# Sub-bucket tile table, its register loads, and the PE/DVE schedule of the fused build and first-layer loop

A Trainium2 kernel in raw Bass, reviewed for correctness before it was run.

## The reference

~~~python
import numpy as np
import jax
import jax.numpy as jnp
def _softmax(x, axis=-1):
    return jax.nn.softmax(x, axis=axis)
def _gelu(x):
    return jax.nn.gelu(x, approximate=True)
def _silu(x):
    return jax.nn.silu(x)
def _sigmoid(x):
    return jax.nn.sigmoid(x)
def _layernorm(x, axis=-1, eps=1e-05):
    m = jnp.mean(x, axis=axis, keepdims=True)
    v = jnp.var(x, axis=axis, keepdims=True)
    return (x - m) / jnp.sqrt(v + eps)
def _scatter_add(tgt, idx, src, axis=0):
    return tgt.at[idx].add(src)
def _segment_sum(src, seg, n):
    return jax.ops.segment_sum(src, seg, n)
kernel_name = 'mk_gnn_preln_d2_gnn_r8_1e7563'
def setup_inputs(seed: int=0):
    np.random.seed(seed)
    _w = jnp.asarray
    def _rec_inputs():
        import jax
        import jax.numpy as jnp
        _gk = jax.random.key(seed)
        x = -0.000202 + 1 * jax.random.normal(jax.random.fold_in(_gk, 1), (12500, 64), jnp.float32)
        src = jax.random.randint(jax.random.fold_in(_gk, 2), (200000,), 0, 12500, jnp.int32)
        dst = jnp.minimum((12500 * jax.random.uniform(jax.random.fold_in(_gk, 3), (200000,)) ** 2.0).astype(jnp.int32), 99999)
        _o = jnp.argsort(dst, stable=True)
        src = src[_o]
        dst = dst[_o]
        edge_attr_50 = jax.random.uniform(jax.random.fold_in(_gk, 12), (200000, 50), jnp.float32, 0.0, 1)
        return (x, src, dst, edge_attr_50)
    x, src, dst, edge_attr_50 = _rec_inputs()
    def _L0_gnn_setup():
        import jax, jax.numpy as jnp
        import numpy as np
        N = 12500
        E = 200000
        D_IN, D_H, D_OUT = (64, 64, 64)
        def _gcn_conv(x, W, b, src, dst, norm):
            h = x @ W
            msg = h[src] * norm[:, None]
            out = jax.ops.segment_sum(msg, dst, num_segments=N)
            return out + b
        key = jax.random.key(seed)
        ks = jax.random.split(key, 8)
        node_embed = jax.random.normal(ks[0], (N, D_IN), dtype=jnp.float32)
        message_edge = jax.random.randint(ks[1], (2, E), 0, N, dtype=jnp.int32)
        s = 0.05
        W1 = jax.random.normal(ks[2], (D_IN, D_H), dtype=jnp.float32) * s
        b1 = jnp.zeros((D_H,), dtype=jnp.float32)
        W2 = jax.random.normal(ks[3], (D_H, D_H), dtype=jnp.float32) * s
        b2 = jnp.zeros((D_H,), dtype=jnp.float32)
        W3 = jax.random.normal(ks[4], (D_H, D_OUT), dtype=jnp.float32) * s
        b3 = jnp.zeros((D_OUT,), dtype=jnp.float32)
        return {'node_embed': node_embed, 'message_edge': message_edge, 'W1': W1, 'b1': b1, 'W2': W2, 'b2': b2, 'W3': W3, 'b3': b3}
    _L0_gnn_all = _L0_gnn_setup()
    _L0_gnn_in = {k: v for k, v in _L0_gnn_all.items() if k in ('W1', 'b1', 'W2', 'b2', 'W3', 'b3')}
    del _L0_gnn_all
    def _L1_gnn_setup():
        import jax, jax.numpy as jnp
        import numpy as np
        N_NODES = 12500
        N_EDGES = 200000
        D_IN = 64
        D_RADIAL = 50
        D_HIDDEN = 64
        D_OUT = 64
        key = jax.random.key(seed)
        ks = jax.random.split(key, 10)
        x = jax.random.normal(ks[0], (N_NODES, D_IN), dtype=jnp.float32)
        edge_basis = jax.random.uniform(ks[1], (N_EDGES, D_RADIAL), dtype=jnp.float32)
        src = jax.random.randint(ks[2], (N_EDGES,), 0, N_NODES, dtype=jnp.int32)
        dst = jax.random.randint(ks[3], (N_EDGES,), 0, N_NODES, dtype=jnp.int32)
        def lin(k, fan_in, fan_out):
            k1, k2 = jax.random.split(k)
            bound = 1.0 / np.sqrt(fan_in)
            W = jax.random.uniform(k1, (fan_out, fan_in), minval=-bound, maxval=bound, dtype=jnp.float32)
            b = jax.random.uniform(k2, (fan_out,), minval=-bound, maxval=bound, dtype=jnp.float32)
            return (W, b)
        W_pre, b_pre = lin(ks[4], D_IN, D_HIDDEN)
        W_rad, b_rad = lin(ks[5], D_RADIAL, D_HIDDEN)
        W_post, b_post = lin(ks[6], D_HIDDEN, D_OUT)
        return {'x': x, 'edge_basis': edge_basis, 'src': src, 'dst': dst, 'W_pre': W_pre, 'b_pre': b_pre, 'W_rad': W_rad, 'b_rad': b_rad, 'W_post': W_post, 'b_post': b_post}
    _L1_gnn_all = _L1_gnn_setup()
    _L1_gnn_in = {k: v for k, v in _L1_gnn_all.items() if k in ('W_pre', 'b_pre', 'W_rad', 'b_rad', 'W_post', 'b_post')}
    del _L1_gnn_all
    return {'x': x, 'src': src, 'dst': dst, 'edge_attr_50': edge_attr_50, 'L0_gnn_W1': _L0_gnn_in['W1'], 'L0_gnn_b1': _L0_gnn_in['b1'], 'L0_gnn_W2': _L0_gnn_in['W2'], 'L0_gnn_b2': _L0_gnn_in['b2'], 'L0_gnn_W3': _L0_gnn_in['W3'], 'L0_gnn_b3': _L0_gnn_in['b3'], 'L1_gnn_W_pre': _L1_gnn_in['W_pre'], 'L1_gnn_b_pre': _L1_gnn_in['b_pre'], 'L1_gnn_W_rad': _L1_gnn_in['W_rad'], 'L1_gnn_b_rad': _L1_gnn_in['b_rad'], 'L1_gnn_W_post': _L1_gnn_in['W_post'], 'L1_gnn_b_post': _L1_gnn_in['b_post']}
def reference(x, src, dst, edge_attr_50, L0_gnn_W1, L0_gnn_b1, L0_gnn_W2, L0_gnn_b2, L0_gnn_W3, L0_gnn_b3, L1_gnn_W_pre, L1_gnn_b_pre, L1_gnn_W_rad, L1_gnn_b_rad, L1_gnn_W_post, L1_gnn_b_post):
    import jax
    import jax.numpy as jnp
    def _L0_gnn_ref(node_embed, message_edge, W1, b1, W2, b2, W3, b3):
        import jax, jax.numpy as jnp
        import numpy as np
        N = 12500
        E = 200000
        D_IN, D_H, D_OUT = (64, 64, 64)
        def _gcn_conv(x, W, b, src, dst, norm):
            h = x @ W
            msg = h[src] * norm[:, None]
            out = jax.ops.segment_sum(msg, dst, num_segments=N)
            return out + b
        loop = jnp.arange(N, dtype=message_edge.dtype)
        src = jnp.concatenate([message_edge[0], loop])
        dst = jnp.concatenate([message_edge[1], loop])
        deg = jax.ops.segment_sum(jnp.ones_like(dst, dtype=jnp.float32), dst, num_segments=N)
        dinv = jnp.where(deg > 0, jax.lax.rsqrt(deg), 0.0)
        norm = dinv[src] * dinv[dst]
        x = jax.nn.relu(_gcn_conv(node_embed, W1, b1, src, dst, norm))
        x = jax.nn.relu(_gcn_conv(x, W2, b2, src, dst, norm))
        return _gcn_conv(x, W3, b3, src, dst, norm)
    def _L1_gnn_ref(x, edge_basis, src, dst, W_pre, b_pre, W_rad, b_rad, W_post, b_post):
        import jax, jax.numpy as jnp
        import numpy as np
        N_NODES = 12500
        N_EDGES = 200000
        D_IN = 64
        D_RADIAL = 50
        D_HIDDEN = 64
        D_OUT = 64
        hv = x @ W_pre.T + b_pre
        filt = edge_basis @ W_rad.T + b_rad
        msg = hv[src] * filt
        h = jax.ops.segment_sum(msg, dst, num_segments=N_NODES)
        return jax.nn.silu(h @ W_post.T + b_post)
    edge_index = jnp.stack([src, dst])
    h = jnp.maximum(_layernorm(x, axis=-1), 0.0)
    x = x + _L0_gnn_ref(h, edge_index, L0_gnn_W1, L0_gnn_b1, L0_gnn_W2, L0_gnn_b2, L0_gnn_W3, L0_gnn_b3)
    h = jnp.maximum(_layernorm(x, axis=-1), 0.0)
    x = x + _L1_gnn_ref(h, edge_attr_50, src, dst, L1_gnn_W_pre, L1_gnn_b_pre, L1_gnn_W_rad, L1_gnn_b_rad, L1_gnn_W_post, L1_gnn_b_post)
    return x
_drawn_inputs = setup_inputs
def setup_inputs(seed=0):
    import zlib
    import numpy as np
    out = dict(_drawn_inputs(seed))
    spreads = {'L0_gnn_b1': (0.0, 0.8), 'L0_gnn_b2': (0.0, 0.298), 'L0_gnn_b3': (0.0, 0.1)}
    factors = {'L0_gnn_W1': 3.163, 'L0_gnn_W2': 3.169}
    for name, (base, spread) in spreads.items():
        noise = np.random.default_rng([zlib.crc32(name.encode()), seed]).standard_normal(out[name].shape)
        drawn = base * np.exp(spread * noise) if base else spread * noise
        out[name] = jnp.asarray(drawn.astype(out[name].dtype))
    for name, factor in factors.items():
        out[name] = (out[name] * factor).astype(out[name].dtype)
    return out
~~~

## The kernel before

This version passed the check below.

Parts that the change does not touch are left out, as marked.

~~~python
from contextlib import ExitStack, nullcontext
import concourse.bass as bass
import numpy as np
from concourse import mybir
F32 = mybir.dt.float32
BF16 = mybir.dt.bfloat16
F16 = mybir.dt.float16
F8 = mybir.dt.float8e4
I32 = mybir.dt.int32
ALU = mybir.AluOpType
ACT = mybir.ActivationFunctionType
AX = mybir.AxisListType
REDUCE = bass.bass_isa.ReduceOp
P = 128
NODES, EDGES, D, RADIAL = 12500, 200000, 64, 50
WINDOWS = -(-NODES // P)
LAST = NODES - (WINDOWS - 1) * P
PAD_NODES = WINDOWS * P
SPAN = 160
MORE = 128
SUMS = PAD_NODES + SPAN
BLOCK_TILES = 8
BLOCK = BLOCK_TILES * P
BLOCKS = -(-EDGES // BLOCK)
TILES = BLOCKS * BLOCK_TILES
SLOTS = 4
ROUNDS = BLOCKS // SLOTS
ROUND_TILES = SLOTS * BLOCK_TILES
GATHERED = 16 * BLOCK_TILES
GROUP = 7
GROUPS = WINDOWS // GROUP
HEAD = 50
HEAD_NODES = HEAD * P
PAIRS = HEAD // 2
SUB = 8
SETS = 4
STRIDE = 1024
TURNS = P // SUB
SUBS = HEAD * P // SUB
JOINT = SUB * WINDOWS
MAIN = 2
EXTRA = 1
UNIT = 16
GCN_LAYERS = 3
PASSES = GCN_LAYERS + 1
EPS = 1e-5
assert BLOCKS % SLOTS == 0 and SUB * WINDOWS <= STRIDE and (P // SUB) % SETS == 0 and WINDOWS % GROUP == 0 and GROUPS % 2 == 0 and HEAD % 2 == 0
def PROJECT(p):
    return 2 * p
def COLLECT(p):
    return 2 * p + 1
POST = 2 * GCN_LAYERS + 1
def gnn_program(nc, x, src, dst, radial, W1, b1, W2, b2, W3, b3, W_pre, b_pre, W_rad, b_rad, W_post, b_post, out):
    ctx = ExitStack()
    with ctx:
        def sbuf(name, shape, dt=F32):
            return ctx.enter_context(nc.sbuf_tensor(name, shape, dt))
        def sem(name):
            return ctx.enter_context(nc.semaphore(name))
        def cut(buffer, at, n):
            return buffer[:, at:at + n]
        table = nc.dram_tensor("table", (PAD_NODES, D), F32, kind="Internal").ap()
        table_pw = table.rearrange("(p w) f -> p w f", w=WINDOWS)
        counts = nc.dram_tensor("counts", (HEAD, P, WINDOWS * P // 4), F32, kind="Internal").ap()
        row_i = sbuf("row_i", [P, TILES], I32)
        dst_rel = sbuf("dst_rel", [P, TILES])
        row_stage = sbuf("row_stage", [P, ROUND_TILES], I32)
        node = sbuf("node", [P, WINDOWS, D])
        sumT = sbuf("sumT", [P, SUMS])
# ... lines 70 to 121 left out
        dst_hi = sumT[:, TILES:2 * TILES].bitcast(I32)
        sub_count = sumT[0:1, 0:SUBS]
        sub_end = sumT[0:1, SUBS:2 * SUBS]
        sub_tmp = sumT[0:1, 2 * SUBS:3 * SUBS]
        sub_i = sumT[0:1, 3 * SUBS:4 * SUBS].bitcast(I32)
        tmp = sbuf("tmp", [P, GROUP, D])
        base_f = tmp[:, :, :].rearrange("p w f -> p (w f)")[0:1, 0:BLOCKS]
        iota_i = tmp[:, :, :].rearrange("p w f -> p (w f)").bitcast(I32)
        iota = sbuf("iota", [P, SPAN])
        iota16 = sbuf("iota16", [P, SPAN], BF16)
        ident = sbuf("ident", [P, P])
        both_halves = sbuf("both_halves", [P, D])
        pick = sbuf("pick", [P, P // SUB])
        start = sbuf("start", [P, WINDOWS])
        one = sbuf("one", [P, 1])
        span_f = sbuf("span_f", [1, BLOCKS])
        block_no = sumT[0:1, 4 * SUBS:4 * SUBS + BLOCKS]
        block_min = sumT[0:1, 4 * SUBS + BLOCKS:4 * SUBS + 2 * BLOCKS]
        base_shift = sbuf("base_shift", [P, BLOCKS])
        span_i = sbuf("span_i", [1, BLOCKS], I32)
        base = sbuf("base", [1, BLOCKS], I32)
        more = sbuf("more", [1, BLOCKS], I32)
        sub_tile = sbuf("sub_tile", [1, SUBS], I32)
        sub_more = sbuf("sub_more", [1, SUBS], I32)
        found = sbuf("found", [P, TURNS])
        found_ring = sbuf("found_ring", [P, 2, TURNS])
        check_p = sbuf("check_p", [P, 2])
        check = sbuf("check", [P, 2])
        mode_f = sbuf("mode_f", [1, 8])
        mode = sbuf("mode", [1, 8], I32)
        deg = sbuf("deg", [P, WINDOWS])
        root = sbuf("root", [P, WINDOWS])
        dinv = sbuf("dinv", [P, WINDOWS])
        mean = sbuf("mean", [P, WINDOWS])
        var = sbuf("var", [P, WINDOWS])
        std = sbuf("std", [P, WINDOWS])
# ... lines 158 to 164 left out
        B_PRE, B_POST = 3, 4
        ps = ctx.enter_context(nc.psum_tensor("ps", [P, 8, 512], F32))
# ... lines 167 to 233 left out
        nf_staged = sem("nf_staged")
        flipped = sem("flipped")
        fn_staged = sem("fn_staged")
        z_ready = sem("z_ready")
        z_used = sem("z_used")
        table_written = sem("table_written")
        y_ready = sem("y_ready")
        exp_made = sem("exp_made")
        exp_ready = sem("exp_ready")
        out_ready = sem("out_ready")
        out_written = sem("out_written")
        N_LOADS = 4 + 5 + 5 + 2
        N_CONSTS = 9
        def groups(g, n=1):
            return bass.ds(g * GROUP, n * GROUP)
        def nodes(g):
            return bass.ds(g * (GROUP * P), GROUP * P)
        def over_features(column):
            return column.unsqueeze(2).to_broadcast((P, column.shape[1], D))
        def over_windows(row, n):
            return row.unsqueeze(1).to_broadcast((P, n, D))
        FUSED, REDO, LAST_PASS = -1, 0, GCN_LAYERS
        class Pass:
            def __init__(self, eng, p):
                low = ROUNDS - 2
# ... lines 259 to 263 left out
                elif p == REDO:
                    self.rounds = eng.value_load(mode[0:1, 5:6], min_val=0, max_val=ROUNDS)
                    self.before = eng.value_load(mode[0:1, 1:2], min_val=2, max_val=ROUNDS)
                else:
                    rounds = eng.value_load(mode[0:1, 3:4], min_val=2, max_val=ROUNDS)
                    before = eng.value_load(mode[0:1, 6:7], min_val=2, max_val=2 * ROUNDS)
# ... lines 270 to 285 left out
            def gathers(self, i):
                return (i + self.before) * GATHERED + GATHERED
        def earlier(pair):
            return nc.s_assert_within(pair - 1, 0, PAIRS - 2, skip_runtime_bounds_check_because="pair is over 0")
        def below(pair):
# ... lines 291 to 314 left out
        def _(sp):
# ... lines 316 to 334 left out
            with sp.Fori(0, PAIRS) as i:
                for h in range(2):
                    sp.wait_ge(sub_copied, i * (2 * TURNS) + ((h + 1) * TURNS + 2))
                    sp.sem_inc(sp_turn, 1)
                    sp.dma_start(counts[bass.ds(i * 2 + h, 1), :, :].rearrange("a p n -> p (a n)"),
# ... lines 340 to 346 left out
            for p in range(1, GCN_LAYERS):
                write_table(p)
                pairs = sp.value_load(mode[0:1, 4:5], min_val=0, max_val=PAIRS)
                with sp.If(pairs > 0):
                    with sp.Fori(0, pairs) as i:
                        for h in range(2):
                            sp.wait_ge(dense_ready, i * 2 + (p * HEAD + h + 1))
                            sp.sem_inc(sp_turn, 1)
                            sp.dma_start(count_bytes[:, h, :],
# ... lines 356 to 364 left out
            with sp.Fori(1, ROUNDS) as r:
                for j in range(SLOTS):
                    sp.wait_ge(filter_ready, r * SLOTS + (j + 1 - SLOTS))
                    sp.dma_start(radial_sb[0:RADIAL, j, :],
                                 radial[:, bass.ds(r * (SLOTS * BLOCK) + j * BLOCK, BLOCK)]
                                 ).then_inc(radial_loaded[j], 16)
            with sp.Fori(0, GROUPS - 1) as g:
# ... lines 372 to 374 left out
            sp.wait_ge(out_ready, GROUPS + 1)
            first = (GROUPS - 1) * GROUP
            sp.dma_start(out[first * P:(WINDOWS - 1) * P, :].rearrange("(w p) f -> p w f", p=P),
                         node[:, first:WINDOWS - 1, :]).then_inc(out_written, 16)
            sp.dma_start(out[(WINDOWS - 1) * P:NODES, :], node[0:LAST, WINDOWS - 1, :]).then_inc(out_written, 16)
            sp.wait_ge(out_written, 16 * (GROUPS + 1))
        @block.gpsimd
        def _(pool):
            nc.gpsimd.memset(xs[:, WINDOWS - 1, :], 0.0).then_inc(xs_cleared, 1)
            nc.gpsimd.memset(ident[:, :], 0.0).then_inc(consts_made, 1)
            nc.gpsimd.memset(one[:, :], 1.0).then_inc(consts_made, 1)
            nc.gpsimd.memset(found[:, :], 0.0).then_inc(consts_made, 1)
            nc.gpsimd.iota(iota_i[:, 0:SPAN], pattern=[[1, SPAN]], base=0, channel_multiplier=0).then_inc(consts_made, 1)
            nc.gpsimd.iota(iota_i[:, SPAN:SPAN + WINDOWS], pattern=[[MORE, WINDOWS]], base=SPAN,
                           channel_multiplier=0).then_inc(consts_made, 1)
            nc.gpsimd.iota(iota_block, pattern=[[1, P], [0, BLOCK_TILES]], base=0, channel_multiplier=0,
                           allow_small_or_imprecise_dtypes=True).then_inc(consts_made, 1)
            nc.gpsimd.iota(sub_start[:, :], pattern=[[STRIDE, SUBS]], base=0, channel_multiplier=0,
                           allow_small_or_imprecise_dtypes=True).then_inc(consts_made, 1)
            nc.gpsimd.iota(block_no, pattern=[[1, BLOCKS]], base=0, channel_multiplier=0,
                           allow_small_or_imprecise_dtypes=True).then_inc(consts_made, 1)
            pool.wait_ge(consts_made, N_CONSTS - 1)
            nc.gpsimd.affine_select(out=ident[:, :], in_=ident[:, :], compare_op=ALU.not_equal, fill=1.0,
                                    base=0, pattern=[[-1, P]], channel_multiplier=1).then_inc(consts_made, 1)
            pool.wait_ge(block_range, 2)
            nc.gpsimd.partition_all_reduce(range_p1, range_p, P, REDUCE.max).then_inc(range_all, 1)
            pool.wait_ge(z_used, (PROJECT(0) + 1) * GROUPS + 2)
            nc.gpsimd.iota(iota_joint, pattern=[[1, JOINT]], base=0, channel_multiplier=0,
                           allow_small_or_imprecise_dtypes=True).then_inc(turns_made, 1)
            nc.gpsimd.iota(iota_main, pattern=[[1, P], [0, MAIN]], base=0, channel_multiplier=0,
                           allow_small_or_imprecise_dtypes=True).then_inc(turns_made, 1)
            def gather(at, i, j):
                pool.sem_inc(gather_turn, 1)
                for k in range(BLOCK_TILES):
                    c = j * BLOCK_TILES + k
# ... lines 410 to 421 left out
            pool.wait_ge(check_ready, 2)
            nc.gpsimd.partition_all_reduce(check[:, :], check_p[:, :], P, REDUCE.add).then_inc(check_all, 1)
            pool.wait_ge(mode_ready, 1)
            for p in range(PASSES):
# ... lines 426 to 432 left out
                if p == GCN_LAYERS - 1:
                    pool.wait_ge(sums_done, GCN_LAYERS)
                    nc.gpsimd.memset(radial_sb[:, :, :], 1.0).then_inc(radial_ones, 1)
        @block.scalar
        def _(act):
            def square_root(n, to, of):
                act.wait_ge(root_wanted, n + 1)
                nc.scalar.activation(to, of, ACT.Sqrt).then_inc(root_ready, 1)
            def project(p):
                def features(g2, h):
                    act.wait_ge(h_ready, g2 * 2 + (p * GROUPS + h + 1))
                    nc.scalar.activation(stage_nf[:, h, :, :], node[:, groups(g2 * 2 + h), :], ACT.Relu).then_inc(nf_staged, 1)
                def transposed(g2, h):
                    act.wait_ge(flipped, g2 * 2 + (p * GROUPS + h + 1))
                    nc.scalar.copy(stage_fn[0:D, h, :], ps_t[h][0:D, 0:GROUP * P]).then_inc(fn_staged, 1)
                by_turns(act, features, transposed)
            def stage_sums(s, g2, h, rows):
# ... lines 450 to 462 left out
            def evict(i, h, t):
                act.wait_ge(main_used, i * (2 * TURNS) + (h * TURNS + t + 1 + SETS))
                act.sem_inc(act_turn, 1)
                of = ps_count[t % 2].rearrange("p a (q d) -> p a q d", d=SUB)
                to = count_ring[:, h, :, t * SUB:(t + 1) * SUB].rearrange("p (a q) d -> p a q d", a=2)
                nc.scalar.activation(to, of, ACT.Identity, scale=float(UNIT), saturate=True,
                                     accum_out=found_ring[:, h, t:t + 1]).then_inc(sub_copied, 1)
            act.wait_ge(tail_known, 1)
            at = Pass(act, FUSED)
            for j in range(SLOTS):
                stage_rows(at, 0, j)
            act.wait_ge(consts_made, N_CONSTS)
            with act.Fori(0, PAIRS) as i:
                for h in range(2):
# ... lines 477 to 518 left out
        def _(dve):
# ... lines 520 to 525 left out
            def layernorm(n):
# ... lines 527 to 545 left out
                nc.vector.tensor_tensor(node[:, :, :], node[:, :, :], over_features(rstd[:, :]),
                                        ALU.mult).then_inc(h_ready, GROUPS)
            def one_hot(to, columns, tile0, rel):
                for k in range(BLOCK_TILES):
                    one = nc.vector.tensor_scalar(to[:, k, :], columns, rel[:, bass.ds(tile0 + k, 1)], None,
                                                  ALU.is_equal)
                return one
            def tile_hots(to, columns, of):
                return nc.vector.tensor_tensor(to, columns, of.unsqueeze(1).to_broadcast(to.shape), ALU.is_equal)
            def split_rows(at, i, j):
# ... lines 556 to 562 left out
                after(1)
                nc.vector.tensor_tensor(rest, whole, high, ALU.subtract).then_inc(split_step, 1)
                after(2)
                nc.vector.tensor_copy(middle, rest).then_inc(split_step, 1)
                after(3)
                nc.vector.tensor_tensor(split_low[j % 2], rest, middle, ALU.subtract).then_inc(split_ready, 1)
            def add_sum(at, i, j, n):
                dve.wait_ge(summed, at.turn(i, j + 3))
                first = dve.value_load(base[0:1, bass.ds(at.block(i, j), 1)], min_val=0, max_val=NODES)
                to = sumT[0:n, bass.ds(first, SPAN)]
                dve.wait_ge(slot_free, at.turn(i, j + SLOTS))
                nc.vector.tensor_tensor(to, to, ps_sum[0:n, j % 2, 0:SPAN], ALU.add).then_inc(slot_free, 1)
            def add_more(at, i, j, sums):
                n = dve.value_load(more[0:1, bass.ds(at.block(i, j), 1)], min_val=0, max_val=WINDOWS)
                with dve.If(n > 0):
# ... lines 578 to 580 left out
                    with dve.Fori(0, n) as m:
                        nc.vector.tensor_scalar(rel_more[:, :], dst_rel[:, bass.ds(at.block(i, j) * BLOCK_TILES, BLOCK_TILES)],
                                                start[:, bass.ds(m, 1)], None, ALU.subtract).then_inc(more_rel, 1)
                        dve.wait_ge(more_rel, dve.snap(count))
                        one_hot(onehot_more, iota[:, 0:MORE], 0, rel_more).then_inc(more_ready, 1)
# ... lines 586 to 589 left out
                        to = sumT[0:D, bass.ds(start_at, MORE)]
                        nc.vector.tensor_tensor(to, to, sums[0:D, :], ALU.add).then_inc(more_added, 1)
                        dve.wait_ge(more_added, dve.snap(count))
                        dve.reg_add(count, count, 1)
            def take_dense(p, i, h):
                dve.wait_ge(dense_ready, i * 2 + (p * HEAD + h + 3))
                nc.vector.tensor_reduce(dense_sum[:, h, :], ps_dense[:, h, :].rearrange("p (c f) -> p f c", c=3),
                                        AX.X, ALU.add).then_inc(dense_summed, 1)
                dve.wait_ge(dense_summed, i * 2 + (p * HEAD + h + 3))
                mine = node[:, bass.ds(i * 2 + h, 1), :].rearrange("p a f -> p (a f)")
                nc.vector.scalar_tensor_tensor(mine, dense_sum[:, h, :], 1.0 / UNIT, mine,
# ... lines 601 to 671 left out
            dve.wait_ge(loaded, 16 * N_LOADS)
            dve.wait_ge(consts_made, N_CONSTS)
            then(nc.vector.tensor_copy(dst_rel[:, :], dst_i))
            then(nc.vector.tensor_copy(iota[:, :], iota_i[:, 0:SPAN]))
# ... lines 676 to 687 left out
            by_block = dst_rel[:, :].rearrange("p (b k) -> p b k", k=BLOCK_TILES)
            nc.vector.tensor_reduce(range_p[:, 0:BLOCKS], by_block, AX.X, ALU.min, negate=True).then_inc(block_range, 1)
            nc.vector.tensor_reduce(range_p[:, BLOCKS:], by_block, AX.X, ALU.max).then_inc(block_range, 1)
            settle()
            then(nc.vector.tensor_single_scalar(row_i[:, :], src_i, P - 1, ALU.bitwise_and))
# ... lines 693 to 732 left out
            settle()
            then(nc.vector.tensor_single_scalar(mode[:, 7:8], mode[:, 7:8], SLOTS.bit_length() - 1,
                                                ALU.logical_shift_right))
            settle()
            then(nc.vector.tensor_scalar(mode_f[:, 0:1], mode[:, 7:8], float(ROUNDS - 2), None, ALU.min))
            settle()
            then(nc.vector.tensor_scalar(mode_f[:, 1:2], mode_f[:, 0:1], -1.0, float(ROUNDS), ALU.mult, ALU.add))
            settle()
            nc.vector.tensor_copy(mode[:, 0:2], mode_f[:, 0:2]).then_inc(tail_known, 1)
            dve.wait_ge(deg_used, BLOCKS + 2)
            nc.vector.tensor_copy(deg[:, :], ps_deg).then_inc(deg_ready, 1)
            dve.wait_ge(sub_counted, 1)
            then(nc.vector.tensor_copy(sub_count.rearrange("a (w b s) -> a b s w", b=2, s=P // SUB // 2),
                                       ps_sub.rearrange("a b (s w) -> a b s w", w=HEAD)))
            settle()
            then(nc.vector.memset(sub_tmp, 0.0))
            settle()
            then(nc.vector.tensor_tensor_scan(sub_end, sub_count, sub_tmp, 0.0, ALU.add, ALU.add))
            settle()
            def shifted(to, of):
                then(nc.vector.tensor_copy(sub_i, of))
                settle()
                then(nc.vector.tensor_single_scalar(to, sub_i, 7, ALU.logical_shift_right))
                settle()
            then(nc.vector.tensor_tensor(sub_tmp, sub_end, sub_count, ALU.subtract))
            settle()
            shifted(sub_tile[:, :], sub_tmp)
            then(nc.vector.tensor_scalar(sub_tmp, sub_end, -1.0, 0.0, ALU.add, ALU.max))
            settle()
            shifted(sub_more[:, :], sub_tmp)
            then(nc.vector.tensor_tensor(sub_tmp, sub_more[:, :], sub_tile[:, :], ALU.subtract))
            settle()
            then(nc.vector.tensor_scalar(sub_tmp, sub_tmp, float(1 - MAIN + EXTRA - 1), 0.0, ALU.add, ALU.max))
            settle()
            then(nc.vector.tensor_copy(sub_i, sub_tmp))
            settle()
            nc.vector.tensor_single_scalar(sub_more[:, :], sub_i, EXTRA.bit_length() - 1,
                                           ALU.logical_shift_right).then_inc(sub_ready, 1)
            dve.wait_ge(sub_ready, 1)
            then(nc.vector.memset(sumT[:, HEAD_NODES:], 0.0))
            nc.vector.tensor_reduce(check_p[:, 1:2], deg[:, 0:HEAD], AX.X, ALU.add).then_inc(check_ready, 1)
            dve.wait_ge(check_ready, 1)
            nc.vector.tensor_scalar(deg[:, :], deg[:, :], 1.0, None, ALU.add).then_inc(root_wanted, 1)
            dve.wait_ge(root_ready, 1)
            then(nc.vector.reciprocal(dinv[:, :], root[:, :]))
            extra_turn = [dve.alloc_register(f"dve_extra{a}") for a in range(2)]
            for turn in extra_turn:
                dve.reg_mov(turn, 1)
            def joint_hot(to, sub, t):
                return nc.vector.tensor_scalar(to, iota_joint, sub_start[:, bass.ds(sub, 1)], joint_of[:, bass.ds(t, 1)],
                                               ALU.add, ALU.is_equal)
            def extra_hots(a, sub, t):
                turn = dve.snap(extra_turn[a], min_val=1, max_val=1 << 16)
                dve.wait_ge(extra_used[a], turn)
                tile_hots(src_extra[a], iota_main[:, :, 0:EXTRA], src_rem[:, bass.ds(t, EXTRA)])
                for k in range(EXTRA):
                    made = joint_hot(joint_extra[a][k], sub, t + k)
                made.then_inc(extra_ready[a], 1)
                dve.reg_add(extra_turn[a], extra_turn[a], 1)
            def extra_tile(t0, step):
                return nc.s_assert_within(
                    t0 + step * EXTRA + MAIN, 0, TILES - EXTRA,
# ... lines 795 to 804 left out
            def project(p):
# ... lines 806 to 818 left out
                if p < GCN_LAYERS:
                    at = steps[0]
                    dve.wait_ge(z_used, (PROJECT(p) + 1) * GROUPS + 2)
                    with dve.Fori(0, GROUPS) as g:
                        mine = node[:, groups(g), :]
                        part = [parts[:, groups(g), c * D:(c + 1) * D] for c in range(3)]
                        def after(k):
                            dve.wait_ge(step, g * 4 + (at + k))
                        after(0)
                        nc.vector.tensor_copy(part[0], mine).then_inc(step, 1)
                        after(1)
                        nc.vector.tensor_tensor(tmp[:, :, :], mine, part[0], ALU.subtract).then_inc(step, 1)
                        after(2)
                        nc.vector.tensor_copy(part[1], tmp[:, :, :]).then_inc(step, 1)
                        after(3)
                        nc.vector.tensor_tensor(part[2], tmp[:, :, :], part[1], ALU.subtract).then_inc(step, 1)
                    steps[0] += 4 * GROUPS
                    settle()
                    dve.drain().then_inc(parts_ready, 1)
            def subs(s4):
                dve.load(tile_regs, sub_tile[0:1, bass.ds(s4 * SETS, SETS)])
                dve.load(more_regs, sub_more[0:1, bass.ds(s4 * SETS, SETS)])
                for a in range(SETS):
                    sub = s4 * SETS + a
                    t0 = counted(tile_regs[a], EDGES // P)
                    n = counted(more_regs[a], TILES // EXTRA)
                    dve.wait_ge(main_used, s4 * SETS + (a + 1))
                    tile_hots(src_main[a], iota_main, src_rem[:, bass.ds(t0, MAIN)])
                    for k in range(MAIN):
                        made = joint_hot(joint_main[a][k], sub, t0 + k)
                    made.then_inc(main_ready, 1)
                    with dve.If(n > 1):
                        with dve.Fori(0, n >> 1) as m2:
                            for b in range(2):
                                extra_hots(b, sub, extra_tile(t0, m2 * 2 + b))
                    with dve.If((n & 1) > 0):
                        extra_hots(0, sub, extra_tile(t0, n - 1))
            def keep_found(i, h):
                dve.wait_ge(sub_copied, i * (2 * TURNS) + ((h + 1) * TURNS + 2))
                dve.wait_ge(found_kept, i * 2 + (h + 2))
                nc.vector.tensor_tensor(found[:, :], found[:, :], found_ring[:, h, :], ALU.add).then_inc(found_kept, 1)
            def build_and_first_layer():
                dve.wait_ge(table_written, 16 * GROUPS)
                at = Pass(dve, FUSED)
                with dve.Fori(0, PAIRS) as i:
                    for j in range(SLOTS):
                        h = j // 2
                        with dve.Fori(0, P // SUB // SETS // 2) as q:
                            subs(i * (2 * P // SUB // SETS) + j * (P // SUB // SETS // 2) + q)
                        if j == 0:
                            with dve.If(i > 0):
                                last = earlier(i)
                                take_dense(0, last, 0)
                                keep_found(last, 1)
                                with dve.If(last < at.rounds):
                                    add_sum(at, last, SLOTS - 1, P)
                        if j == 2:
# ... lines 876 to 883 left out
                keep_found(PAIRS - 1, 1)
                with dve.If(at.rounds > PAIRS - 1):
                    add_sum(at, PAIRS - 1, SLOTS - 1, P)
                with dve.If(at.rounds > PAIRS):
                    with dve.Fori(PAIRS, at.rounds) as i:
                        for j in range(SLOTS):
                            split_block(at, i, j)
                            if j:
                                add_sum(at, i, j - 1, P)
                            add_more(at, i, j, ps_more_fused[j % 2])
                        add_sum(at, i, SLOTS - 1, P)
            count = dve.alloc_register("dve_count")
            dve.reg_mov(count, 1)
            dve.sem_inc(split_ready, 1)
            dve.sem_inc(found_kept, 2)
            layernorm(2)
            project(0)
            dve.wait_ge(sub_ready, 1)
            dve.wait_ge(turns_made, 2)
            build_and_first_layer()
            dve.wait_ge(sub_copied, SUBS + 2)
            dve.wait_ge(found_kept, HEAD + 2)
            nc.vector.tensor_reduce(check_p[:, 0:1], found[:, :], AX.X, ALU.add).then_inc(check_ready, 1)
            dve.wait_ge(main_used, SUBS + SETS)
            then(nc.vector.memset(sumT[:, 0:HEAD_NODES], 0.0))
            take_dense(0, PAIRS - 1, 0)
            take_dense(0, PAIRS - 1, 1)
            settle()
            dve.wait_ge(dense_taken, HEAD + 2)
            dve.wait_ge(check_all, 1)
            then(nc.vector.tensor_scalar(mean[:, 1:2], check[:, 1:2], float(UNIT), None, ALU.mult))
            settle()
# ... lines 916 to 966 left out
            def closing_y(g2, h):
                mine = node[:, groups(g2 * 2 + h), :]
                z = z_of(POST, g2, h)
                nc.vector.tensor_tensor(mine, z, over_windows(bias[:, B_POST, :], GROUP), ALU.add).then_inc(z_used, 1)
                dve.wait_ge(z_used, g2 * 2 + (POST * GROUPS + h + 3))
                nc.vector.tensor_scalar(gated[:, h, :, :], mine, -87.0, None, ALU.max).then_inc(y_ready, 1)
# ... lines 973 to 986 left out
        def _(pe):
# ... lines 988 to 998 left out
            def product_z(s, g2, h, w):
# ... lines 1000 to 1005 left out
                z.then_inc(z_ready, 1)
            def product(to, j, mats, messages):
                for k in range(BLOCK_TILES):
                    of = msg[:, j % 2, k * D:(k + 1) * D] if messages else rows[:, j, k * D:(k + 1) * D]
                    s = nc.tensor.matmul(to, of, mats[:, k, :], start=(k == 0), stop=(k == BLOCK_TILES - 1))
                return s
            def product_split(to, j):
                for k in range(BLOCK_TILES):
                    mat = onehot16[:, j % 2, k, :]
# ... lines 1015 to 1019 left out
            def dense_window(p, i, h):
                pe.wait_ge(counts_loaded[h], i * 16 + (16 * (p - 1) * PAIRS + 16))
                pe.wait_ge(dense_taken, i * 2 + (p * HEAD + h + 1))
                pe.sem_inc(pe_turn, 1)
                for q in range(WINDOWS):
# ... lines 1025 to 1076 left out
            pe.wait_ge(loaded, 16 * N_LOADS)
            pe.wait_ge(consts_made, N_CONSTS)
            def deg_block(b, a, first, last):
                pe.wait_ge(deg_hot, b + 1)
# ... lines 1081 to 1084 left out
            deg_block(0, 0, True, False)
            deg_block(1, 1, False, False)
            with pe.Fori(1, BLOCKS // 2 - 1) as b2:
                for a in range(2):
                    deg_block(b2 * 2 + a, a, False, False)
            deg_block(BLOCKS - 2, 0, False, False)
            deg_block(BLOCKS - 1, 1, False, True)
            pe.wait_ge(deg_ready, 1)
            for s in range(P // SUB):
                at = s % (P // SUB // 2) * HEAD
                n = nc.tensor.matmul(ps_sub[:, s // (P // SUB // 2), at:at + HEAD], pick[:, s:s + 1], deg[:, 0:HEAD],
                                     start=True, stop=True)
            n.then_inc(sub_counted, 1)
            extra_turn = [pe.alloc_register(f"pe_extra{a}") for a in range(2)]
            for turn in extra_turn:
                pe.reg_mov(turn, 1)
            def joint_tile(to, sources, joint, k, first):
                for c in range(2):
                    m = nc.tensor.matmul(to[:, c, :], sources[:, :, k], joint[k][:, c * (JOINT // 2):(c + 1) * (JOINT // 2)],
                                         start=first, stop=True, skip_group_check=not first)
                return m
            def dense_part(i, h, part):
                if part == 0:
                    pe.wait_ge(sub_copied, i * (2 * TURNS) + ((h + 1) * TURNS + 2))
                    pe.wait_ge(dense_taken, i * 2 + (h + 1))
                    pe.sem_inc(pe_turn, 1)
                for q in range(part * (WINDOWS // 2), (part + 1) * (WINDOWS // 2)):
                    d = nc.tensor.matmul(ps_dense[:, h, :], count_ring[:, h, q, :], parts[:, q, :],
                                         start=(q == 0), stop=(q == WINDOWS - 1))
                if part == 1:
                    d.then_inc(dense_ready, 1)
            def extra_tiles(to, a):
                pe.wait_ge(extra_ready[a], pe.snap(extra_turn[a]))
                for k in range(EXTRA):
                    m = joint_tile(to, src_extra[a], joint_extra[a], k, False)
                m.then_inc(extra_used[a], 1)
                pe.reg_add(extra_turn[a], extra_turn[a], 1)
            more_regs = [pe.alloc_register(f"pe_more{a}") for a in range(SETS)]
            def subs(s4):
                pe.load(more_regs, sub_more[0:1, bass.ds(s4 * SETS, SETS)])
                for a in range(SETS):
                    n = nc.s_assert_within(pe.snap(more_regs[a]), 0, TILES // EXTRA,
                                           skip_runtime_bounds_check_because="it was made from a count of edges")
                    to = ps_count[a % 2]
                    pe.wait_ge(sub_copied, s4 * SETS + (a + 1))
                    pe.wait_ge(main_ready, s4 * SETS + (a + 1))
                    pe.sem_inc(pe_turn, 1)
                    for k in range(MAIN - 1):
                        joint_tile(to, src_main[a], joint_main[a], k, k == 0)
                    with pe.If(n > 1):
                        with pe.Fori(0, n >> 1):
                            for b in range(2):
                                extra_tiles(to, b)
                    with pe.If((n & 1) > 0):
                        extra_tiles(to, 0)
                    joint_tile(to, src_main[a], joint_main[a], MAIN - 1, False).then_inc(main_used, 1)
            def build_and_first_layer():
                at = Pass(pe, FUSED)
                with pe.Fori(0, PAIRS) as i:
                    for j in range(SLOTS):
                        with pe.Fori(0, P // SUB // SETS // 2) as q:
                            subs(i * (2 * P // SUB // SETS) + j * (P // SUB // SETS // 2) + q)
                        if j < 2:
                            with pe.If(i > 0):
                                dense_part(earlier(i), 1, j)
                        else:
                            dense_part(i, 0, j - 2)
                        with pe.If(i < at.rounds):
                            split_block(at, i, j, ps_more_fused[j % 2])
                for part in range(2):
                    dense_part(PAIRS - 1, 1, part)
                with pe.If(at.rounds > PAIRS):
                    with pe.Fori(PAIRS, at.rounds) as i:
                        for j in range(SLOTS):
                            split_block(at, i, j, ps_more_fused[j % 2])
            count = pe.alloc_register("pe_count")
            pe.reg_mov(count, 1)
            pair_next = pe.alloc_register("pe_pair")
            project(0, w_gcn[0][:, :])
            pe.wait_ge(z_used, (PROJECT(0) + 1) * GROUPS + 2)
            pe.wait_ge(parts_ready, 1)
            pe.wait_ge(sub_ready, 1)
            pe.wait_ge(tail_known, 1)
            build_and_first_layer()
            pe.wait_ge(mode_ready, 1)
            for p in range(PASSES):
                if p:
                    project(p, (w_gcn + [w_pre])[p][:, :])
                edge_pass(p)
                if p < GCN_LAYERS:
                    with pe.Fori(0, GROUPS // 2) as g2:
                        for h in range(2):
                            product_z(COLLECT(p), g2, h, both_halves[:, :])
            with pe.Fori(0, GROUPS // 2) as g2:
                for h in range(2):
                    product_z(POST, g2, h, w_post[:, :])
def kernel(x, src, dst, edge_attr_50, L0_gnn_W1, L0_gnn_b1, L0_gnn_W2, L0_gnn_b2, L0_gnn_W3, L0_gnn_b3,
# ... lines 1182 to 1184 left out
    def by_tile(a, fill):
        a = np.concatenate([np.asarray(a), np.full(BLOCKS * BLOCK - EDGES, fill, np.int32)])
        return np.ascontiguousarray(a.reshape(TILES, P).T)
    def row(b):
        return np.ascontiguousarray(np.asarray(b).reshape(1, -1))
# ... lines 1190 to 1206 left out
    args = {name: nc.dram_tensor(f"in_{name}", a.shape, mybir.dt.from_np(a.dtype), kind="ExternalInput").ap()
            for name, a in arrays.items()}
    out = nc.dram_tensor("out", (NODES, D), F32, kind="ExternalOutput").ap()
# ... lines 1210 to 1213 left out
~~~

## The change

The sub-bucket start tiles and extra-tile counts move into one interleaved table, so that a single register load brings in a whole set. Each set's load is issued during the previous set, with a zeroed pad set after the last, to hide its latency. On the tensor engine the common case without extra tiles takes a short Else path. The dense first-layer product is cut into four parts instead of two, one after each set of four sub-buckets.

~~~diff
--- before.py
+++ after.py
@@ -43,9 +43,9 @@
 UNIT = 16
 GCN_LAYERS = 3
 PASSES = GCN_LAYERS + 1
 EPS = 1e-5
-assert BLOCKS % SLOTS == 0 and SUB * WINDOWS <= STRIDE and (P // SUB) % SETS == 0 and WINDOWS % GROUP == 0 and GROUPS % 2 == 0 and HEAD % 2 == 0
+assert BLOCKS % SLOTS == 0 and SUB * WINDOWS <= STRIDE and (P // SUB) % SETS == 0 and WINDOWS % GROUP == 0 and GROUPS % 2 == 0 and HEAD % 2 == 0 and P // SUB // SETS == 4
 def PROJECT(p):
     return 2 * p
 def COLLECT(p):
     return 2 * p + 1
@@ -140,10 +140,11 @@
         base_shift = sbuf("base_shift", [P, BLOCKS])
         span_i = sbuf("span_i", [1, BLOCKS], I32)
         base = sbuf("base", [1, BLOCKS], I32)
         more = sbuf("more", [1, BLOCKS], I32)
-        sub_tile = sbuf("sub_tile", [1, SUBS], I32)
-        sub_more = sbuf("sub_more", [1, SUBS], I32)
+        sub_table = sbuf("sub_table", [1, 2 * (SUBS + SETS)], I32)
+        by_sets = sub_table[:, 0:2 * SUBS].rearrange("a (s two k) -> a s two k", two=2, k=SETS)
+        sub_tile, sub_more = by_sets[:, :, 0, :], by_sets[:, :, 1, :]
         found = sbuf("found", [P, TURNS])
         found_ring = sbuf("found_ring", [P, 2, TURNS])
         check_p = sbuf("check_p", [P, 2])
         check = sbuf("check", [P, 2])
@@ -242,9 +243,9 @@
         exp_ready = sem("exp_ready")
         out_ready = sem("out_ready")
         out_written = sem("out_written")
         N_LOADS = 4 + 5 + 5 + 2
-        N_CONSTS = 9
+        N_CONSTS = 10
         def groups(g, n=1):
             return bass.ds(g * GROUP, n * GROUP)
         def nodes(g):
             return bass.ds(g * (GROUP * P), GROUP * P)
@@ -383,8 +384,9 @@
             nc.gpsimd.memset(xs[:, WINDOWS - 1, :], 0.0).then_inc(xs_cleared, 1)
             nc.gpsimd.memset(ident[:, :], 0.0).then_inc(consts_made, 1)
             nc.gpsimd.memset(one[:, :], 1.0).then_inc(consts_made, 1)
             nc.gpsimd.memset(found[:, :], 0.0).then_inc(consts_made, 1)
+            nc.gpsimd.memset(sub_table[:, 2 * SUBS:], 0).then_inc(consts_made, 1)
             nc.gpsimd.iota(iota_i[:, 0:SPAN], pattern=[[1, SPAN]], base=0, channel_multiplier=0).then_inc(consts_made, 1)
             nc.gpsimd.iota(iota_i[:, SPAN:SPAN + WINDOWS], pattern=[[MORE, WINDOWS]], base=SPAN,
                            channel_multiplier=0).then_inc(consts_made, 1)
             nc.gpsimd.iota(iota_block, pattern=[[1, P], [0, BLOCK_TILES]], base=0, channel_multiplier=0,
@@ -748,26 +750,28 @@
             then(nc.vector.memset(sub_tmp, 0.0))
             settle()
             then(nc.vector.tensor_tensor_scan(sub_end, sub_count, sub_tmp, 0.0, ALU.add, ALU.add))
             settle()
+            def sets_of(subs):
+                return subs.rearrange("a (s k) -> a s k", k=SETS)
             def shifted(to, of):
                 then(nc.vector.tensor_copy(sub_i, of))
                 settle()
-                then(nc.vector.tensor_single_scalar(to, sub_i, 7, ALU.logical_shift_right))
+                then(nc.vector.tensor_single_scalar(to, sets_of(sub_i), 7, ALU.logical_shift_right))
                 settle()
             then(nc.vector.tensor_tensor(sub_tmp, sub_end, sub_count, ALU.subtract))
             settle()
-            shifted(sub_tile[:, :], sub_tmp)
+            shifted(sub_tile, sub_tmp)
             then(nc.vector.tensor_scalar(sub_tmp, sub_end, -1.0, 0.0, ALU.add, ALU.max))
             settle()
-            shifted(sub_more[:, :], sub_tmp)
-            then(nc.vector.tensor_tensor(sub_tmp, sub_more[:, :], sub_tile[:, :], ALU.subtract))
+            shifted(sub_more, sub_tmp)
+            then(nc.vector.tensor_tensor(sets_of(sub_tmp), sub_more, sub_tile, ALU.subtract))
             settle()
             then(nc.vector.tensor_scalar(sub_tmp, sub_tmp, float(1 - MAIN + EXTRA - 1), 0.0, ALU.add, ALU.max))
             settle()
             then(nc.vector.tensor_copy(sub_i, sub_tmp))
             settle()
-            nc.vector.tensor_single_scalar(sub_more[:, :], sub_i, EXTRA.bit_length() - 1,
+            nc.vector.tensor_single_scalar(sub_more, sets_of(sub_i), EXTRA.bit_length() - 1,
                                            ALU.logical_shift_right).then_inc(sub_ready, 1)
             dve.wait_ge(sub_ready, 1)
             then(nc.vector.memset(sumT[:, HEAD_NODES:], 0.0))
             nc.vector.tensor_reduce(check_p[:, 1:2], deg[:, 0:HEAD], AX.X, ALU.add).then_inc(check_ready, 1)
@@ -835,25 +839,26 @@
                     steps[0] += 4 * GROUPS
                     settle()
                     dve.drain().then_inc(parts_ready, 1)
             def subs(s4):
-                dve.load(tile_regs, sub_tile[0:1, bass.ds(s4 * SETS, SETS)])
-                dve.load(more_regs, sub_more[0:1, bass.ds(s4 * SETS, SETS)])
                 for a in range(SETS):
                     sub = s4 * SETS + a
                     t0 = counted(tile_regs[a], EDGES // P)
                     n = counted(more_regs[a], TILES // EXTRA)
+                    if a == SETS - 1:
+                        dve.load(tile_regs + more_regs, sub_table[0:1, bass.ds((s4 + 1) * (2 * SETS), 2 * SETS)])
                     dve.wait_ge(main_used, s4 * SETS + (a + 1))
                     tile_hots(src_main[a], iota_main, src_rem[:, bass.ds(t0, MAIN)])
                     for k in range(MAIN):
                         made = joint_hot(joint_main[a][k], sub, t0 + k)
                     made.then_inc(main_ready, 1)
-                    with dve.If(n > 1):
-                        with dve.Fori(0, n >> 1) as m2:
-                            for b in range(2):
-                                extra_hots(b, sub, extra_tile(t0, m2 * 2 + b))
-                    with dve.If((n & 1) > 0):
-                        extra_hots(0, sub, extra_tile(t0, n - 1))
+                    with dve.If(n > 0):
+                        with dve.If(n > 1):
+                            with dve.Fori(0, n >> 1) as m2:
+                                for b in range(2):
+                                    extra_hots(b, sub, extra_tile(t0, m2 * 2 + b))
+                        with dve.If((n & 1) > 0):
+                            extra_hots(0, sub, extra_tile(t0, n - 1))
             def keep_found(i, h):
                 dve.wait_ge(sub_copied, i * (2 * TURNS) + ((h + 1) * TURNS + 2))
                 dve.wait_ge(found_kept, i * 2 + (h + 2))
                 nc.vector.tensor_tensor(found[:, :], found[:, :], found_ring[:, h, :], ALU.add).then_inc(found_kept, 1)
@@ -899,8 +904,9 @@
             layernorm(2)
             project(0)
             dve.wait_ge(sub_ready, 1)
             dve.wait_ge(turns_made, 2)
+            dve.load(tile_regs + more_regs, sub_table[0:1, 0:2 * SETS])
             build_and_first_layer()
             dve.wait_ge(sub_copied, SUBS + 2)
             dve.wait_ge(found_kept, HEAD + 2)
             nc.vector.tensor_reduce(check_p[:, 0:1], found[:, :], AX.X, ALU.add).then_inc(check_ready, 1)
@@ -1102,17 +1108,18 @@
                 for c in range(2):
                     m = nc.tensor.matmul(to[:, c, :], sources[:, :, k], joint[k][:, c * (JOINT // 2):(c + 1) * (JOINT // 2)],
                                          start=first, stop=True, skip_group_check=not first)
                 return m
+            cuts = [0, 25, 50, 74, WINDOWS]
             def dense_part(i, h, part):
                 if part == 0:
                     pe.wait_ge(sub_copied, i * (2 * TURNS) + ((h + 1) * TURNS + 2))
                     pe.wait_ge(dense_taken, i * 2 + (h + 1))
                     pe.sem_inc(pe_turn, 1)
-                for q in range(part * (WINDOWS // 2), (part + 1) * (WINDOWS // 2)):
+                for q in range(cuts[part], cuts[part + 1]):
                     d = nc.tensor.matmul(ps_dense[:, h, :], count_ring[:, h, q, :], parts[:, q, :],
                                          start=(q == 0), stop=(q == WINDOWS - 1))
-                if part == 1:
+                if part == 3:
                     d.then_inc(dense_ready, 1)
             def extra_tiles(to, a):
                 pe.wait_ge(extra_ready[a], pe.snap(extra_turn[a]))
                 for k in range(EXTRA):
@@ -1120,39 +1127,48 @@
                 m.then_inc(extra_used[a], 1)
                 pe.reg_add(extra_turn[a], extra_turn[a], 1)
             more_regs = [pe.alloc_register(f"pe_more{a}") for a in range(SETS)]
             def subs(s4):
-                pe.load(more_regs, sub_more[0:1, bass.ds(s4 * SETS, SETS)])
                 for a in range(SETS):
                     n = nc.s_assert_within(pe.snap(more_regs[a]), 0, TILES // EXTRA,
                                            skip_runtime_bounds_check_because="it was made from a count of edges")
+                    if a == SETS - 1:
+                        pe.load(more_regs, sub_table[0:1, bass.ds((s4 + 1) * (2 * SETS) + SETS, SETS)])
                     to = ps_count[a % 2]
-                    pe.wait_ge(sub_copied, s4 * SETS + (a + 1))
-                    pe.wait_ge(main_ready, s4 * SETS + (a + 1))
-                    pe.sem_inc(pe_turn, 1)
-                    for k in range(MAIN - 1):
-                        joint_tile(to, src_main[a], joint_main[a], k, k == 0)
-                    with pe.If(n > 1):
-                        with pe.Fori(0, n >> 1):
-                            for b in range(2):
-                                extra_tiles(to, b)
-                    with pe.If((n & 1) > 0):
-                        extra_tiles(to, 0)
-                    joint_tile(to, src_main[a], joint_main[a], MAIN - 1, False).then_inc(main_used, 1)
+                    def main_begins():
+                        pe.wait_ge(sub_copied, s4 * SETS + (a + 1))
+                        pe.wait_ge(main_ready, s4 * SETS + (a + 1))
+                        pe.sem_inc(pe_turn, 1)
+                        for k in range(MAIN - 1):
+                            joint_tile(to, src_main[a], joint_main[a], k, k == 0)
+                    def main_ends():
+                        joint_tile(to, src_main[a], joint_main[a], MAIN - 1, False).then_inc(main_used, 1)
+                    with pe.If(n > 0):
+                        main_begins()
+                        with pe.If(n > 1):
+                            with pe.Fori(0, n >> 1):
+                                for b in range(2):
+                                    extra_tiles(to, b)
+                        with pe.If((n & 1) > 0):
+                            extra_tiles(to, 0)
+                        main_ends()
+                    with pe.Else():
+                        main_begins()
+                        main_ends()
             def build_and_first_layer():
                 at = Pass(pe, FUSED)
                 with pe.Fori(0, PAIRS) as i:
                     for j in range(SLOTS):
-                        with pe.Fori(0, P // SUB // SETS // 2) as q:
-                            subs(i * (2 * P // SUB // SETS) + j * (P // SUB // SETS // 2) + q)
-                        if j < 2:
-                            with pe.If(i > 0):
-                                dense_part(earlier(i), 1, j)
-                        else:
-                            dense_part(i, 0, j - 2)
+                        for q in range(2):
+                            subs(i * (2 * P // SUB // SETS) + (j * 2 + q))
+                            if j < 2:
+                                with pe.If(i > 0):
+                                    dense_part(earlier(i), 1, j * 2 + q)
+                            else:
+                                dense_part(i, 0, (j - 2) * 2 + q)
                         with pe.If(i < at.rounds):
                             split_block(at, i, j, ps_more_fused[j % 2])
-                for part in range(2):
+                for part in range(4):
                     dense_part(PAIRS - 1, 1, part)
                 with pe.If(at.rounds > PAIRS):
                     with pe.Fori(PAIRS, at.rounds) as i:
                         for j in range(SLOTS):
@@ -1164,8 +1180,9 @@
             pe.wait_ge(z_used, (PROJECT(0) + 1) * GROUPS + 2)
             pe.wait_ge(parts_ready, 1)
             pe.wait_ge(sub_ready, 1)
             pe.wait_ge(tail_known, 1)
+            pe.load(more_regs, sub_table[0:1, SETS:2 * SETS])
             build_and_first_layer()
             pe.wait_ge(mode_ready, 1)
             for p in range(PASSES):
                 if p:
~~~

## The check

The check is the build for the chip, then a run in the instruction-level simulator with its race detector on. The run must end, and the outputs must be finite and agree with the reference within bounds. The ways it can end:

A. it passes
B. a data race: two accesses to the same memory (SBUF, PSUM or DRAM) that nothing orders, a PSUM bank conflict among them
C. a semaphore race: a wait that different increments can meet, or an increment or clear that is not ordered with a wait and can change what the wait sees
D. deadlock or hang: instructions wait on each other for ever, whether the build finds the cycle, the simulator stops, or the run times out
E. NaN or inf turns up in an output or on the way
F. wrong values: finite, but they differ from the reference by more than the check allows
G. a read of memory that was never written or still holds another tile's data, or an access out of bounds
H. the build refuses the kernel: no space, an operand or instruction that the hardware rules do not allow, or a check of the builder such as low-precision accumulation
I. the chip stops the program with an error

## The review, before the run

Constants: WINDOWS = 98, SUBS = 800, SETS = 4, TURNS = 16, PAIRS = 25, MAIN = 2, EXTRA = 1. The new assert holds, since 128 // 8 // 4 == 4.

**Table layout.** `sub_table` has 2·804 = 1608 words. `by_sets` is [1, 200, 2, 4], so set s holds its tiles at 8s..8s+3 and its counts at 8s+4..8s+7. DVE loads eight words at (s4+1)·8 into `tile_regs + more_regs`, which matches that order. PE loads four words at (s4+1)·8 + 4. The largest s4 is 24·8+7 = 199, so the last loads cover 1600..1607 and 1604..1607, both inside the tensor. The first loads, `0:2 * SETS` and `SETS:2 * SETS`, fetch set 0.

**Pad and initial values.** GpSimd clears words 1600..1607 and increments `consts_made`. Before the affine select there are four memsets and five iotas, which is 9 = `N_CONSTS - 1`; the select makes 10. DVE and PE both wait for `N_CONSTS`. Both also wait for `sub_ready` before their first load, and the earlier table writes are settled before that increment.

**Strided DVE writes.** `sets_of(sub_i)` and `sub_more` are both [1, 200, 4]. The subtract keeps its integer inputs and fp32 output. Only the addressing changed.

**Registers overwritten while values are live.** At a == 3, `t0` and `n` are taken from the registers and then the load replaces all of them. PE uses `pe.snap(more_regs[a])`, an eager copy taken before the load. `counted` on DVE is not shown, but it already had to read afresh in every unrolled call, so it very likely snaps too. If it did not, a == 3 would use the next set's tile. This place and the eight-register load deserve the least trust.

**PE/DVE agreement.** Both engines take n from the same table word. DVE's outer `If(n > 0)` only wraps the old conditions. On PE, exactly one of the If and Else branches runs. Each holds one `main_begins` and one `main_ends`, so `main_used` rises once per sub-bucket as before. With MAIN = 2, each branch issues one start matmul and one accumulating matmul into the same `ps_count[a % 2]`. `pe.Else()` does not appear in the code shown before the change, so a builder refusal stays possible.

**Dense parts.** The cuts 0, 25, 50, 74, 98 cover every q once, with start at q = 0 and stop at 97. Part 3 alone increments `dense_ready`. Part indices are j·2+q for j < 2 and (j−2)·2+q otherwise, so each h runs parts 0..3 in order.

- For (i−1, 1), part 0 follows turn 32i+3 and needs `sub_copied` ≥ 32i+2. Turn 32i+1 already waited for that value.
- For (i, 0), part 0 follows turn 32i+19 and needs 32i+18, which turn 32i+17 already required.
- The `dense_taken` waits need take (i−2, 1) and take (i−1, 0). DVE passes both before making the hots that PE has just consumed, so there is no cycle.

**Reuse of `count_ring`.** Reads of h = 1 end after turn 15 of the next pair. Evict writes that half only after `main_used` of turn 16. Reads of h = 0 end before the next pair's turn 0. PE order and `main_used` keep both safe, and no read moved later than before.

**PSUM.** `split_block` still comes at the end of each j, so its start flags still fall near the middle of a dense group and after its end. Between turns 3 and 7 DVE only builds hots. Starting part 0 earlier therefore loses no ordering against a DVE PSUM read.

**Tail.** Four final parts for pair 24 wait for `sub_copied` = 802 and `dense_taken` = 50, both reachable: 48 takes plus the initial 2. The pad values loaded last are never used.

**Resources.** SBUF grows by 32 bytes. The loaded registers stay live through the whole loop, and PE takes 32 snapped counts in one body. Register allocation could object.

**Numerics.** The same products accumulate in the same order.

Chances: A 79%, B 3%, C 1%, D 3%, E 1%, F 3%, G 1%, H 8%, I 1%.

Forecast: A

## The result

The version passed the check. It also gave the right result on a Trainium2 chip.

## An earlier try

An earlier version of this change read memory that it had not written, or went out of bounds:

~~~text
RuntimeError: Attempt to read data for sbuf tensor sub_table (id: 34) accessed memory that's uninitialized
~~~

From that version to this one:

~~~diff
--- before.py
+++ after.py
@@ -238,19 +238,19 @@
         z_ready = sem("z_ready")
         z_used = sem("z_used")
         table_written = sem("table_written")
         y_ready = sem("y_ready")
         exp_made = sem("exp_made")
         exp_ready = sem("exp_ready")
         out_ready = sem("out_ready")
         out_written = sem("out_written")
         N_LOADS = 4 + 5 + 5 + 2
-        N_CONSTS = 9
+        N_CONSTS = 10
         def groups(g, n=1):
             return bass.ds(g * GROUP, n * GROUP)
         def nodes(g):
             return bass.ds(g * (GROUP * P), GROUP * P)
         def over_features(column):
             return column.unsqueeze(2).to_broadcast((P, column.shape[1], D))
         def over_windows(row, n):
             return row.unsqueeze(1).to_broadcast((P, n, D))
         FUSED, REDO, LAST_PASS = -1, 0, GCN_LAYERS
@@ -379,18 +379,19 @@
                          node[:, first:WINDOWS - 1, :]).then_inc(out_written, 16)
             sp.dma_start(out[(WINDOWS - 1) * P:NODES, :], node[0:LAST, WINDOWS - 1, :]).then_inc(out_written, 16)
             sp.wait_ge(out_written, 16 * (GROUPS + 1))
         @block.gpsimd
         def _(pool):
             nc.gpsimd.memset(xs[:, WINDOWS - 1, :], 0.0).then_inc(xs_cleared, 1)
             nc.gpsimd.memset(ident[:, :], 0.0).then_inc(consts_made, 1)
             nc.gpsimd.memset(one[:, :], 1.0).then_inc(consts_made, 1)
             nc.gpsimd.memset(found[:, :], 0.0).then_inc(consts_made, 1)
+            nc.gpsimd.memset(sub_table[:, 2 * SUBS:], 0).then_inc(consts_made, 1)
             nc.gpsimd.iota(iota_i[:, 0:SPAN], pattern=[[1, SPAN]], base=0, channel_multiplier=0).then_inc(consts_made, 1)
             nc.gpsimd.iota(iota_i[:, SPAN:SPAN + WINDOWS], pattern=[[MORE, WINDOWS]], base=SPAN,
                            channel_multiplier=0).then_inc(consts_made, 1)
             nc.gpsimd.iota(iota_block, pattern=[[1, P], [0, BLOCK_TILES]], base=0, channel_multiplier=0,
                            allow_small_or_imprecise_dtypes=True).then_inc(consts_made, 1)
             nc.gpsimd.iota(sub_start[:, :], pattern=[[STRIDE, SUBS]], base=0, channel_multiplier=0,
                            allow_small_or_imprecise_dtypes=True).then_inc(consts_made, 1)
             nc.gpsimd.iota(block_no, pattern=[[1, BLOCKS]], base=0, channel_multiplier=0,
                            allow_small_or_imprecise_dtypes=True).then_inc(consts_made, 1)
~~~

## Which parts matter

Each of these was run through the same check:

- the change without its part at lines 1128 to 1168 (from `to = ps_count[a % 2]`) of the kernel before: was refused by the build ("ValueError: register read before any write: each register below is read on some control-flow path from the start of the program before any instruction writes it. Branch conditions are not evaluated, so a read that a runtime guard keeps from executing until after the first write counts too. For a register the compiler allocates, such a read returns whatever an earlier program left in the physical register it is assigned. /   engine PE: /     PE_pe_more0: first read by instruction I-10152 (RegisterMove) in block build_and_first_layer_fori_10146_loop, emitt")

## Why

The version passed, and it gave the right result on a chip. Two places are decided by runs of other versions that failed. Most of the rest is closed by reading.

**The pad set.** At a == 3 DVE loads eight words at `(s4 + 1) * (2 * SETS)`. The largest s4 is 24·8 + 3·2 + 1 = 199, so that load covers words 1600..1607. PE reads 1604..1607. `by_sets` covers only `0:2 * SUBS`, that is words 0..1599, so no table write reaches the pad.

The earlier try differs only by the missing pad memset and its count. It was stopped with "accessed memory that's uninitialized" on `sub_table`. No sub-bucket uses the pad values, but the load still counts as a read. `nc.gpsimd.memset(sub_table[:, 2 * SUBS:], 0)` closes this.

**The constants count.** The memset is a tenth increment, so `N_CONSTS = 10` belongs to it. Nine increments precede the affine select, and `N_CONSTS - 1` waits for all of them. With 9 left in place, the select's wait for 8 could pass with one increment outstanding. A wait for 9 elsewhere could pass before the select. Not run.

**The first set.** `subs` now takes its values before it loads the next set's, so set 0 must be loaded ahead of the loop. PE does this with `pe.load(more_regs, sub_table[0:1, SETS:2 * SETS])`, after its wait for `sub_ready`.

The run without the part at lines 1128 to 1168 lacks that line. The build refused it, because `PE_pe_more0` is read by a RegisterMove before any write. That part also holds the If/Else and the four dense calls, but the message concerns the register alone. DVE's matching line before its own loop was not left out in any run.

**Overwriting registers in use.** At a == 3 the load replaces the registers just after `t0` and `n` are taken. On PE `n` comes from `pe.snap(more_regs[a])`. The RegisterMove in the message reads `pe_more0`, which fits a copy made there. Had the load come before the snap, set s would have used set s+1's count for its last sub-bucket. Not run. The body of `counted` on DVE is left out, so only the right results speak for it.

**One main pair per sub-bucket.** The If and Else on PE each call `main_begins` and `main_ends` once. `main_used` and `pe_turn` therefore keep their counts, and each of the two halves of `ps_count[a % 2]` still opens with one start matmul, since `joint_tile` issues one matmul per half. DVE branches on the same table word.

**Four dense parts.** `cuts = [0, 25, 50, 74, WINDOWS]` covers q = 0..97 once. `stop` falls in part 3, which alone increments `dense_ready`. A leftover `part == 1` would have announced the sum at q = 49. Not run.

Part 0 now follows the first four sub-buckets of its half-pass. For (i−1, 1) it needs `sub_copied` ≥ 32i+2, which sub-bucket 32i+1 has already waited for. For (i, 0) it needs 32i+18, already required at 32i+17. Part 3 stands at the same place as the old last part, so the `count_ring` halves are not held longer.

**What stays open.** The PSUM bank map and DVE's step at j == 2 are left out. That the dense groups keep clear of other start flags and DVE reads there rests on the passing runs. Part 0 itself now comes ahead of four sub-buckets that used to precede it.

## On a chip

The version also ran on a Trainium2 chip and gave the right result, so little is left open for these inputs. That rests on the reported run alone: nothing shown covers other edge distributions with different extra-tile counts, or any gain in time.

## The review in hindsight

The forecast was right. The deciding step was the bound on the prefetch: s4 reaches 199, the last loads cover 1600..1607, and GpSimd clears exactly those words with `N_CONSTS` raised to match. The earlier try shows that this was the place to check. The review also tied the first loads to set 0; the left-out run confirms for PE that a load before the loop is needed.

Two steps were stated more firmly than the printed code allowed. "DVE passes both before making the hots that PE has just consumed" is visible for take (i−1, 0), which stands after j == 0. For take (i−2, 1) it leans on lines left out at j == 2. Calling `pe.snap` "an eager copy" was also unproved then; the RegisterMove in the build message now supports it. The review also counted one start and one accumulating matmul per branch, where `joint_tile` issues two of each, one per half; this does not change its conclusion.

Its doubt about `pe.Else()` and register allocation was reasonable, and the build settled it.

## What to carry to other kernels

When a load is moved one trip ahead, check both ends. The first trip needs a load before the loop. Here the builder refused a register read before any write, but that check does not cover a register that still holds an older value. The last trip reads one set past the data, and that pad must lie inside the tensor and be written before the read, even though nothing uses its values. When a new producer signals a shared count, add up every increment against every wait on it again.
